# A change to a kernel

A Trainium2 kernel in raw Bass. Each change is traced through the code before it is run; then its result is given, and at the end why.

## The inputs

From the reference program:

~~~python
kernel_name = 'mk_gnn_resnorm_d4_gnn_r8_9682b7'
~~~

The reference program's inputs, by name, type and shape:

~~~text
x: float32 [12500, 128]
src: int32 [200000]
dst: int32 [200000]
L0_gnn_Wl1: float32 [128, 128]
L0_gnn_bl1: float32 [128]
L0_gnn_Wr1: float32 [128, 128]
L0_gnn_br1: float32 [128]
L0_gnn_att1: float32 [128]
L0_gnn_bias1: float32 [128]
L0_gnn_Wl2: float32 [128, 128]
L0_gnn_bl2: float32 [128]
L0_gnn_Wr2: float32 [128, 128]
L0_gnn_br2: float32 [128]
L0_gnn_att2: float32 [128]
L0_gnn_bias2: float32 [128]
L1_gnn_w_weight: float32 [128, 128]
L1_gnn_w_bias: float32 [128]
L1_gnn_a_weight: float32 [256]
L1_gnn_a_bias: float32 [1]
L1_gnn_trans_weight: float32 [128, 256]
L1_gnn_trans_bias: float32 [128]
L1_gnn_ln_gamma: float32 [128]
L1_gnn_ln_beta: float32 [128]
L2_gnn_W1: float32 [1, 256]
L2_gnn_b1: float32 [1]
L2_gnn_W2: float32 [128, 128]
L2_gnn_b2: float32 [128]
L2_gnn_w_ih: float32 [384, 128]
L2_gnn_w_hh: float32 [384, 128]
L2_gnn_b_ih: float32 [384]
L2_gnn_b_hh: float32 [384]
L3_gnn_W_src: float32 [128, 128]
L3_gnn_W_dst: float32 [128, 128]
L3_gnn_attn: float32 [8, 16]
L3_gnn_W_out: float32 [128, 128]
L3_gnn_b_out: float32 [128]
L3_gnn_gamma: float32 [128]
L3_gnn_beta: float32 [128]
~~~

## The kernel

This version passes the check below. Parts that the changes do not touch are left out, as marked.

~~~python
from contextlib import ExitStack
import concourse.bass as bass
from concourse import mybir
F32 = mybir.dt.float32
BF16 = mybir.dt.bfloat16
I32 = mybir.dt.int32
ALU = mybir.AluOpType
ACT = mybir.ActivationFunctionType
AX = mybir.AxisListType
P = 128
NEG = -1.0e30
SLOPE = 0.2
LN_EPS = 1e-5
G = 16
U = 4
PEEL = 2 * U
CH = 4
NCH = G // CH
# ... lines 19 to 26 left out
class Turn:
# ... lines 28 to 31 left out
    def slot(self, lag=0, slots=U):
        return (self.n - lag) % slots
# ... lines 34 to 37 left out
        self.sem, self.each, self.base = sem, each, base
    def at(self, it, k=0, lag=0):
        if isinstance(it, int):
            it = Turn(it)
        value = self.base + self.each * (it.n - lag) + k + 1
        if it.j is None:
            return (self.sem, value) if it.n >= lag else None
        return self.sem, it.j * (self.each * it.per) + value
# ... lines 46 to 48 left out
    def sem(self, it, lag=0):
        n = it if isinstance(it, int) else it.n
        return self.sems[(n - lag) % len(self.sems)]
    def at(self, it, lag=0):
        if isinstance(it, int):
            it = Turn(it)
        value = self.base + self.gain * ((it.n - lag) // len(self.sems) + 1)
        if it.j is None:
            return (self.sem(it, lag), value) if it.n >= lag else None
        return self.sem(it, lag), it.j * (self.gain * it.per // len(self.sems)) + value
# ... lines 59 to 66 left out
        sem = self.sem(name)
# ... lines 68 to 79 left out
        self.sem, self.n = sem, 0
# ... lines 81 to 86 left out
class On:
# ... lines 88 to 92 left out
    def hold_ge(self, point):
        if point is not None:
            self.eng.wait_ge(*point)
            if not isinstance(point[1], int):
                self.eng.sem_inc(self.anchor, 1)
# ... lines 98 to 116 left out
def build(nc, a, out):
# ... lines 118 to 122 left out
    S = SC * P
    NG = S // G
# ... lines 125 to 145 left out
    with ExitStack() as ctx:
# ... lines 147 to 150 left out
        bank = [ctx.enter_context(nc.psum_tensor(f"bank{n}", [P, 512], F32)) for n in range(8)]
        zeros = sb("zeros", [P, 6 * XW])
        ident = sb("ident", [P, P])
# ... lines 154 to 174 left out
        masked = sb("masked", [P, 2, P])
        seg_fwd = sb("seg_fwd", [P, P])
        seg_max = sb("seg_max", [P, P])
        run_max = sb("run_max", [P, P])
# ... lines 179 to 181 left out
        rescale = sb("rescale", [P, 2, P])
        decay_m = sb("decay_m", [P, P])
# ... lines 184 to 187 left out
        later = sb("later", [1, P])
# ... lines 189 to 262 left out
        def tile_set(k):
# ... lines 264 to 266 left out
            return dict(si=f(P, P).bitcast(I32), d=f(2 * P, P), s=f(3 * P, P),
                        rel=f(4 * P, P), sq=f(5 * P, P), sqi=f(6 * P, P).bitcast(I32), lo=f(7 * P, P),
                        st=f(20 * P, W1), hl=f(8 * P, 3 * P // 2).bitcast(BF16),
                        qi=f(12 * P, P).bitcast(I32), q=f(13 * P, P), r=f(14 * P, P), rr=f(15 * P, P),
                        rri=f(16 * P, P).bitcast(I32), rlo=f(17 * P, P), sl=f(18 * P, 2 * P).bitcast(BF16))
        def sp_prep(e, D):
            w = On(e, anchor)
            e.dma_start(ident[:, :], a["c_ident"]).then_inc(consts_in, 16)
# ... lines 275 to 284 left out
            for c in range(SC):
# ... lines 286 to 301 left out
                e.dma_start(step_tab[c * P:(c + 1) * P, :], t["st"]).then_inc(step_saved.sem(c), 16)
# ... lines 303 to 343 left out
        def pe_prep(e, D):
            w = On(e, anchor)
            e.wait_ge(consts_in, 16 * 6)
            for c in range(SC):
                w.wait_ge(key_spread.at(c))
                w.wait_ge(key_copied.at(c, lag=8))
                e.matmul(bank[c % 8][:, 0:P], kcol[:, c * P:(c + 1) * P], ident[:, :], start=True, stop=True
# ... lines 351 to 353 left out
            for c in range(SC):
# ... lines 355 to 360 left out
                e.transpose(bank[c % 2][:, 0:P], t["rel"], ident[:, :])
                e.transpose(bank[c % 2][:, P:2 * P], t["s"], ident[:, :])
                e.transpose(bank[c % 2][:, 2 * P:3 * P], t["q"], ident[:, :]).then_inc(tile_turned.sem, 1)
                if c == COLS_AT - 1:
                    w.wait_ge(edges_made.at(c - 1))
                    w.wait_ge(cols_made.at(0))
                    e.transpose(bank[COLS_AT % 2][0:3 * SC, 0:P], col3[:, :], ident[:, :]).then_inc(cols_turned.sem, 1)
# ... lines 368 to 441 left out
        def dve_prep_tile(e, c):
# ... lines 443 to 453 left out
            own.did(e.memset(t["st"][:, 0:P + 1], NEG))
            w.wait_ge(own.so_far())
            own.did(e.tensor_tensor(t["st"][:, 1:P], t["d"][:, 1:P], t["d"][:, 0:P - 1], ALU.not_equal))
            own.did(e.tensor_scalar(t["st"][:, P + 1:2 * P + 1], t["d"], t["d"][:, 0:1], NEG, ALU.not_equal, ALU.mult))
            own.did(e.tensor_copy(t["st"][:, 2 * P + 1:2 * P + 2], t["rel"][:, 0:1]))
            own.did(e.tensor_scalar(t["st"][:, 2 * P + 2:3 * P + 2], t["d"], t["d"][:, P - 1:P], NEG, ALU.not_equal, ALU.mult))
            w.wait_ge(own.so_far())
            e.tensor_scalar(t["st"][:, 1:P], t["st"][:, 1:P], NEG, None, ALU.mult).then_inc(step_made.sem, 1)
# ... lines 462 to 507 left out
        class Edges:
            def __init__(self, src_rows, heads, vector, saved):
# ... lines 510 to 518 left out
                four = lambda name: counts.events(name, NCH, NG)
# ... lines 520 to 522 left out
                self.gat = [counts.landing(f"rows_in_chunk{c}_slot", U, CH, NG) for c in range(NCH)]
                self.dist, self.side, self.edist = four("distances"), each("side_sums"), four("edge_distances")
                self.onehot_t = four("onehot_by_node")
                self.wide = heads > 1
# ... lines 527 to 530 left out
                if self.wide:
                    self.scaled, self.scaled_ones, self.half = four("scaled_rows"), four("scaled_ones"), one("old_sums_scaled")
                    self.later = one("maxima_of_later_steps")
                    self.later_row, self.run_first = one("later_maxima_row"), one("maxima_up_to_step")
                self.onehot_e = four("onehot_by_edge") if self.wide else each("weighted_onehot")
                self.block, self.acc = four("block_sums"), each("sums_added")
                self.to_steps, self.lasts, self.carried = one("logits_to_steps"), one("lasts_to_row"), one("carry_to_steps")
                self.to_edges, self.to_nodes = one("maxima_to_edges"), one("factors_to_nodes")
# ... lines 539 to 541 left out
                self.cin, self.run, self.drop, self.shifted = one("carry_in"), one("running_maxima"), one("drop"), one("shifted")
                self.less, self.factors = one("decay_less_one"), one("decay_by_node")
                self.masked = one("masked")
                self.zeroing, self.zeroed = [], None
            def w_last(self, it, lag, c):
                return self.onehot_e.at(it, c if self.wide else c * CH + CH - 1, lag)
# ... lines 548 to 551 left out
        def offsets(e, engine, it, lag, at, unit):
            _, v = nc.values_load_multi_w_load_instructions(
                row_sb[0:1, it.slot(lag), at:at + G].bitcast(I32), engines=[engine], min_val=0, max_val=(NB - 1) * unit,
                skip_runtime_bounds_check_because="the blocks are clamped to NB - 1 where the table is made")
            return v
        def sp_edges(e, L):
            w = On(e, anchor)
            def turn(it):
                u, i = it.slot(), it.number()
                w.hold_ge(L.acc.at(it, G - 1, lag=U))
                w.hold_ge(L.tab.at(it, lag=U))
                e.dma_start(edge_sb[:, u, :], edge_tab[bass.ds(i, 1), :, :].rearrange("o p k -> (o p) k")).then_inc(L.tab.sem(it), 16)
                e.dma_start(oh_rows[0:3, u, :], onehot_tab[:, bass.ds(i * (G * P), G * P)]).then_inc(L.tab.sem(it), 16)
                e.dma_start(row_sb[0:1, u, 0:L.rw], L.row_tab[bass.ds(i, 1), :]).then_inc(L.tab.sem(it), 16)
                for hd in range(L.heads):
                    e.dma_start(step_sb[hd * G:(hd + 1) * G, u, 0:L.SW], step_tab[bass.ds(i * G, G), 0:L.SW]).then_inc(L.tab.sem(it), 16)
                if it.j is None:
                    for table, z0, z1 in L.zeroing[it.n::PEEL]:
                        e.dma_start(table[z0 * P:z1 * P, :].rearrange("(p b) f -> p (b f)", p=P), zeros[:, 0:(z1 - z0) * XW]
                                    ).then_inc(L.zeroed, 16)
            turns(e, NG, 0, turn)
        def pool_edges(e, L):
            w = On(e, anchor)
            w.wait_ge(L.opened.at(0))
            def turn(it):
                u = it.slot()
                w.hold_ge(L.tab.at(it))
                for c in range(NCH):
                    w.hold_ge(L.block.at(it, c, lag=U))
                    for g in range(c * CH, (c + 1) * CH):
                        w.hold_ge(L.side.at(it, g - LEAD) if g >= LEAD else L.side.at(it, g + G - LEAD, lag=1))
                        e.indirect_dma_start(rows[:, u, g, 0:L.width], None, L.src_rows,
                                             bass.IndirectOffsetOnAxis(ap=edge_sb[:, u, g:g + 1].bitcast(I32), axis=0)
                                             ).then_inc(L.gat[c].sem(it), 16)
            turns(e, NG, 0, turn)
        def pe_edges(e, L):
            w = On(e, anchor)
            w.wait_ge(L.opened.at(0))
            RW = L.RW
            lt, st, rt_ = bank[6][0:RW, 0:P], bank[6][:, P:P + RW], bank[6][:, P:P + RW]
            y1, y2 = bank[6][0:1, 2 * P:2 * P + RW], bank[6][0:RW, 3 * P:3 * P + 1]
            y0, y3 = bank[6][0:1, 0:RW], bank[6][0:RW, 3 * P + 1:3 * P + 2]
            def distances(it, c, lag):
                if c == 0:
                    w.hold_ge(L.tab.at(it, lag=lag))
                w.wait_ge(L.onehot_t.at(it, c - 1, lag) if c else L.onehot_t.at(it, NCH - 1, lag + 1))
                e.matmul(bank[0][:, :], oh_w[:, :], oh_rows[:, it.slot(lag), c * CH * P:(c + 1) * CH * P],
                         start=True, stop=True).then_inc(L.dist.sem, 1)
            def side(it, c, at):
                w.wait_ge(L.onehot_t.at(it, c))
                if L.vector:
                    w.wait_ge(L.gat[c].at(it))
                    w.wait_ge(L.larger.at(it, c - 2) if c >= 2 else L.larger.at(it, c + 2, lag=1))
                elif c == 0:
                    w.wait_ge(L.score.at(it, lag=1))
                for k in range(CH):
                    g = c * CH + k
                    oh = oh_node(c)[:, k * P:(k + 1) * P]
                    if L.vector:
                        o = bank[2 + c % 2][:, k * P:(k + 1) * P]
                        e.matmul(o, oh, dst_flat[:, bass.ds(at[g], P)], start=True, stop=False)
                        e.matmul(o, ident[:, :], rows[:, it.slot(), g, 0:P], start=False, stop=True).then_inc(L.side.sem, 1)
                    else:
                        e.matmul(bank[2][:, g:g + 1], oh, dst_flat[:, bass.ds(at[g], 1)], start=True, stop=True).then_inc(L.side.sem, 1)
            def block_sums(it, g):
                if L.wide:
                    if g % CH == 0:
                        w.wait_ge(L.onehot_e.at(it, g // CH, lag=2))
                        w.wait_ge(L.scaled.at(it, g // CH, lag=2))
                        w.wait_ge(L.scaled_ones.at(it, g // CH, lag=2))
                else:
                    w.wait_ge(L.onehot_e.at(it, g, lag=2))
                if g % 2 == 0:
                    w.wait_ge(L.acc.at(it, g - 5, lag=2) if g >= 6 else L.acc.at(it, same_bank_last(g), lag=3))
                r = (xw[:, (g // CH) % 2, (g % CH) * AW:(g % CH) * AW + AW] if L.wide else rows[:, it.slot(2), g, 0:XW])
                ins = e.matmul(sum_bank(g)[:, (g % 2) * AW:(g % 2) * AW + L.aw], oh_e[:, g % 8, :], r,
                               start=True, stop=True)
                if g % CH == CH - 1:
                    ins.then_inc(L.block.sem, 1)
            def edge_distances(it, c, lag):
                w.wait_ge(L.w_last(it, lag, c - 1) if c else L.w_last(it, lag + 1, NCH - 1))
                for k in range(CH):
                    g = c * CH + k
# ... lines 635 to 640 stand in the diff
                    w.hold_ge(L.tab.at(it))
                    at = offsets(e, mybir.EngineType.PE, it, 0, G, P)
                    if not L.vector:
                        distances(it, 0, 0)
                for c in range(NCH):
                    if not L.vector and now and c + 1 < NCH:
                        distances(it, c + 1, 0)
                    if now:
                        side(it, c, at)
                    if L.vector and c < 2 and now:
                        distances(it, c + 2, 0)
                    if L.vector and c >= 2 and it.runs(-1, NG):
                        distances(it, c - 2, -1)
                    if L.wide and c == NCH - 1 and one:
# ... lines 655 to 668 stand in the diff
                            e.transpose(y0, seg_max[0:RW, 0:1], ident[0:RW, 0:RW])
                        e.transpose(y1, seg_max[0:RW, P - 1:P], ident[0:RW, 0:RW]).then_inc(L.lasts.sem, 1)
                    if one and c == 2:
                        w.hold_ge(L.cin_row.at(it, lag=1))
                        ins = e.transpose(y2, cin_row[:, 0:RW], ident[0:1, 0:1])
                        if L.wide:
# ... lines 675 to 686 stand in the diff
                        edge_distances(it, c + 1, 2)
            if L.vector:
                distances(Turn(0), 0, 0)
                distances(Turn(0), 1, 0)
            turns(e, NG, 2, turn, ahead=int(L.vector))
        def act_edges(e, L):
            w = On(e, anchor)
            w.wait_ge(L.opened.at(0))
            RW, heads, hw = L.RW, L.heads, L.hw
            def onehot_by_node(it, c, lag):
                w.wait_ge(L.dist.at(it, c, lag))
                w.wait_ge(L.side.at(it, c * CH + CH - 1, lag + 1))
                e.activation(oh_node(c), bank[0][:, :], ACT.Relu, bias=1.0, scale=-1.0).then_inc(L.onehot_t.sem, 1)
            def onehot_by_edge(it, c):
                w.wait_ge(L.edist.at(it, c, lag=2))
                if L.wide:
                    w.wait_ge(L.block.at(it, c - 2, lag=2) if c >= 2 else L.block.at(it, c + 2, lag=3))
                    s = c % 2 * CH
                    e.activation(oh_e[:, s:s + CH, :].rearrange("p s n -> p (s n)"), bank[7][:, :], ACT.Relu,
                                 bias=1.0, scale=-1.0).then_inc(L.onehot_e.sem, 1)
                    return
                if c == 0:
                    w.wait_ge(L.minus.at(it, lag=2))
                for g in range(c * CH, (c + 1) * CH):
                    w.wait_ge(L.block.at(it, c - 2, lag=2) if c >= 2 else L.block.at(it, c + 2, lag=3))
                    e.activation(oh_e[:, g % 8, :], bank[7][:, (g % CH) * P:(g % CH + 1) * P], ACT.Relu,
                                 bias=weight[:, it.slot(2, 2), g:g + 1], scale=minus_w[:, it.slot(2, 2), g:g + 1]
                                 ).then_inc(L.onehot_e.sem, 1)
            def scaled_ones(it, c):
                if c == 0:
                    w.wait_ge(L.exps.at(it, lag=2))
                w.wait_ge(L.block.at(it, c - 2, lag=2) if c >= 2 else L.block.at(it, c + 2, lag=3))
                e.copy(view(xw[:, c % 2, hw:], [(AW, CH), (hw + 1, heads)]),
                       view(weight[:, it.slot(2, 2), c * CH:(c + 1) * CH], [(1, CH), (G, heads)])).then_inc(L.scaled_ones.sem, 1)
            def turn(it):
                now, one, two = it.runs(0, NG), it.runs(1, NG), it.runs(2, NG)
                if now and not L.vector:
                    onehot_by_node(it, 0, 0)
                if two:
                    w.wait_ge(L.shifted.at(it, lag=2))
                    if L.wide:
                        w.wait_ge(L.scaled.at(it, NCH - 1, lag=3))
                        w.wait_ge(L.scaled_ones.at(it, NCH - 1, lag=3))
                    else:
                        w.wait_ge(L.onehot_e.at(it, G - 1, lag=3))
                    e.activation(weight[:, it.slot(2, 2), 0:RW], shifted[:, 0:RW], ACT.Exp).then_inc(L.exps.sem, 1)
                    w.wait_ge(L.exps.at(it, lag=2))
                    e.mul(minus_w[:, it.slot(2, 2), :], weight[:, it.slot(2, 2), 0:G], -1.0).then_inc(L.minus.sem, 1)
                    onehot_by_edge(it, 0)
                for c in range(NCH):
                    if two and L.wide:
                        scaled_ones(it, c)
                    if two and c:
                        onehot_by_edge(it, c)
                    if not L.vector and now and c + 1 < NCH:
                        onehot_by_node(it, c + 1, 0)
                    if now and L.vector:
                        w.wait_ge(L.side.at(it, c * CH + CH - 1))
                        w.wait_ge(L.summed.at(it, c - 2) if c >= 2 else L.summed.at(it, c + 2, lag=1))
                        e.mul(lrelu[:, c % 2, :], bank[2 + c % 2][:, :], SLOPE).then_inc(L.sloped.sem, 1)
                    if L.vector and c < 2 and now:
                        onehot_by_node(it, c + 2, 0)
                    if L.vector and c >= 2 and it.runs(-1, NG):
                        onehot_by_node(it, c - 2, -1)
                if one:
                    w.wait_ge(L.drop.at(it, lag=1))
                    e.activation(cin[0:RW, 2:3], cin[0:RW, 1:2], ACT.Exp).then_inc(L.decay.sem, 1)
            if L.vector:
                onehot_by_node(Turn(0), 0, 0)
                onehot_by_node(Turn(0), 1, 0)
            turns(e, NG, 2, turn, ahead=int(L.vector))
        def dve_edges(e, L):
            w = On(e, anchor)
            RW, heads, hw = L.RW, L.heads, L.hw
            hg = lambda x: x.rearrange("p (h g) -> p h g", h=heads)
            cv = lambda t, k: t[:, 0:heads * (G + 1)].rearrange("o (h k) -> o h k", h=heads)[:, :, k]
            lt, st, rt_ = bank[6][0:RW, 0:P], bank[6][:, P:P + RW], bank[6][:, P:P + RW]
            y1, y2 = bank[6][0:1, 2 * P:2 * P + RW], bank[6][0:RW, 3 * P:3 * P + 1]
            for point in L.saved:
                w.wait_ge(point)
            e.memset(rows[:, :, :, P:XW], 1.0)
            if L.wide:
# ... lines 769 to 790 left out
            def scaled_rows(it, c):
                if not (L.wide and it.runs(2, NG)):
# ... lines 793 to 796 left out
                e.tensor_tensor(view(xw[:, c % 2, :], [(AW, CH), (hw + 1, heads), (1, hw)]),
                                view(rows[:, it.slot(2), c * CH:(c + 1) * CH, :], [(XW, CH), (hw, heads), (1, hw)]),
                                view(weight[:, it.slot(2, 2), c * CH:(c + 1) * CH], [(1, CH), (G, heads), (0, hw)]),
                                ALU.mult).then_inc(L.scaled.sem, 1)
            def add_first(it, g, at):
                if not it.runs(2, NG) or L.wide and g:
# ... lines 803 to 807 left out
                if L.wide:
                    e.tensor_tensor(acc_tmp[:, g % 2, :].rearrange("p (h d) -> p h d", h=heads),
                                    old.rearrange("p (h d) -> p h d", h=heads),
                                    view(rescale[:, it.slot(2, 2), :], [(1, heads), (0, hw + 1)]), ALU.mult
# ... lines 812 to 814 left out
                e.scalar_tensor_tensor(old, old, rescale[:, it.slot(2, 2), g:g + 1], sum_bank(g)[:, (g % 2) * AW:(g % 2) * AW + L.aw],
                                       ALU.mult, ALU.add).then_inc(L.acc.sem, 1)
            def add_second(it, g, at):
                if not (L.wide and it.runs(2, NG)):
# ... lines 819 to 824 left out
            def turn(it):
                now, one, two = it.runs(0, NG), it.runs(1, NG), it.runs(2, NG)
                at = None
                s1 = it.slot(1)
# ... lines 829 to 831 left out
                if two:
                    w.hold_ge(L.tab.at(it, lag=2))
                    at = offsets(e, mybir.EngineType.DVE, it, 2, 0, AW)
                if two:
                    w.wait_ge(L.to_nodes.at(it, lag=2))
                    if L.wide:
                        e.tensor_scalar(rescale[:, it.slot(2, 2), 0:heads], view(st, [(G, heads)]), 1.0, None, ALU.add).then_inc(L.rescaled.sem, 1)
                    else:
                        e.tensor_scalar(rescale[:, it.slot(2, 2), 0:RW], st, 1.0, None, ALU.add).then_inc(L.rescaled.sem, 1)
                add_first(it, 0, at)
                if one:
                    w.wait_ge(L.to_steps.at(it, lag=1))
                    e.tensor_tensor_scan(seg_fwd[0:RW, :], step_sb[0:RW, s1, 0:P], lt, NEG, ALU.add, ALU.max).then_inc(L.fwd.sem, 1)
# ... lines 845 to 874 left out
                if one and L.wide:
                    w.wait_ge(L.lasts.at(it, lag=1))
                    e.tensor_tensor_scan(view(later[0:1, RW - 1:], [(-1, RW)]), view(row_sb[0:1, s1, L.FL0 + RW - 1:], [(-1, RW)]),
                                         view(bank[6][0:1, RW - 1:], [(-1, RW)]), NEG, ALU.add, ALU.max).then_inc(L.later.sem, 1)
# ... lines 879 to 886 left out
                if one and L.wide:
                    w.wait_ge(L.later.at(it, lag=1))
                    w.wait_ge(L.carried.at(it, lag=2))
                    e.tensor_tensor(hg(later_row[:, 0:RW])[:, :, 0:G - 1], hg(later[:, 0:RW])[:, :, 1:G],
# ... lines 891 to 897 left out
                if one:
                    w.wait_ge(L.carried.at(it, lag=1))
                    if L.wide:
# ... lines 901 to 904 left out
                if one:
                    w.wait_ge(L.cin.at(it, lag=1))
                    if L.wide:
                        e.scalar_tensor_tensor(seg_fwd[0:RW, :], step_sb[0:RW, s1, P + 1:2 * P + 1], cin[0:RW, 0:1],
                                               seg_max[0:RW, :], ALU.add, ALU.max).then_inc(L.run_first.sem, 1)
                    else:
                        e.scalar_tensor_tensor(run_max[0:RW, :], step_sb[0:RW, s1, P + 1:2 * P + 1], cin[0:RW, 0:1],
                                               seg_max[0:RW, :], ALU.add, ALU.max).then_inc(L.run.sem, 1)
                add_second(it, 9, at)
                if one and L.wide:
                    w.wait_ge(L.run_first.at(it, lag=1))
                    e.scalar_tensor_tensor(run_max[0:RW, :], step_sb[0:RW, s1, 2 * P + 2:3 * P + 2], cin[0:RW, 4:5],
                                           seg_fwd[0:RW, :], ALU.add, ALU.max).then_inc(L.run.sem, 1)
                times_att(it, 2)
                if one:
                    w.wait_ge(L.run.at(it, lag=1))
                    e.tensor_tensor(cin[0:RW, 1:2], cin[0:RW, 0:1], run_max[0:RW, 0:1], ALU.subtract).then_inc(L.drop.sem, 1)
# ... lines 922 to 926 left out
                if one:
                    w.wait_ge(L.to_edges.at(it, lag=1))
                    w.wait_ge(L.exps.at(it, lag=2))
                    e.tensor_tensor(shifted[:, 0:RW], masked[:, it.slot(1, 2), 0:RW], rt_, ALU.subtract).then_inc(L.shifted.sem, 1)
# ... lines 931 to 937 left out
                if one:
                    w.wait_ge(L.less.at(it, lag=1))
                    e.tensor_scalar(decay_m[0:RW, :], iota[0:RW, :], step_sb[0:RW, s1, 2 * P + 1:2 * P + 2],
                                    cin[0:RW, 3:4], ALU.is_equal, ALU.mult).then_inc(L.factors.sem, 1)
# ... lines 942 to 948 left out
                if now:
                    u = it.slot()
                    if L.vector:
                        w.wait_ge(L.summed.at(it, NCH - 1))
                    else:
                        w.wait_ge(L.side.at(it, G - 1))
                        for c in range(NCH):
# ... lines 956 to 962 left out
                    e.tensor_tensor(hg(masked[:, it.slot(0, 2), 0:RW]), hg(logit[:, 0:RW]),
                                    view(edge_sb[:, u, 2 * G:], [(0, heads), (1, G)]), ALU.add).then_inc(L.masked.sem, 1)
            long_turns(e, NG, 2, turn, 4 * U)
            w.wait_ge(L.acc.at(NG - 1, G - 1))
        class Sources:
            def __init__(self, free, saved):
# ... lines 969 to 977 left out
                four = lambda name: counts.events(name, NCH, NG)
# ... lines 979 to 988 left out
                self.score, self.leaky, self.masked = one("scores"), one("scores_sloped"), one("masked")
# ... lines 990 to 1001 left out
        def sp_sources(e, S_):
            w = On(e, anchor)
            w.wait_ge(S_.open.at(0, U - 1))
            def turn(it):
                u, i = it.slot(), it.number()
                w.hold_ge(S_.block.at(it, G - 1, lag=U))
                w.hold_ge(S_.same_made.at(it, G - 1, lag=U))
                w.hold_ge(S_.aim_f.at(it, lag=U))
                w.hold_ge(S_.tab.at(it, lag=U))
# ... lines 1011 to 1015 left out
        def pool_sources(e, S_):
# ... lines 1017 to 1020 left out
            def turn(it):
                if not it.runs(1, NG):
                    return
                for g in range(G):
                    k = g % NSUM
                    if g % 2 == 0:
                        w.hold_ge(S_.ready.at(it, g // 2, lag=1))
                    w.hold_ge(S_.scattered(it, k, g // NSUM - G // NSUM))
                    e.indirect_dma_start(scatter_s[k], bass.IndirectOffsetOnAxis(ap=S_.target[:, it.slot(1), g:g + 1], axis=0),
                                         S_.summed[:, g % 8, :], None, compute_op=ALU.add).then_inc(S_.into[k], 16)
            turns(e, NG, 1, turn)
        def pe_sources(e, S_):
# ... lines 1033 to 1036 left out
            def turn(it):
                now, one = it.runs(0, NG), it.runs(1, NG)
                u, v = it.slot(), it.slot(1)
                if now:
                    w.hold_ge(S_.tab.at(it))
                    at = offsets(e, mybir.EngineType.PE, it, 0, 0, AW)
                for c in range(NCH):
# ... lines 1044 to 1048 left out
                    if now:
                        w.wait_ge(S_.onehot_t.at(it, c - 1) if c else S_.onehot_t.at(it, NCH - 1, lag=1))
# ... lines 1051 to 1061 left out
                    if now:
# ... lines 1063 to 1070 left out
                        for h in (2 * c, 2 * c + 1):
                            w.hold_ge(S_.onehot_t.at(it, c))
                            w.hold_ge(S_.kept.at(it, h - 2) if h >= 2 else S_.kept.at(it, h + 6, lag=1))
# ... lines 1074 to 1079 left out
        def act_sources(e, S_):
# ... lines 1081 to 1084 left out
            def turn(it):
                now, one = it.runs(0, NG), it.runs(1, NG)
                u = it.slot()
                for c in range(NCH):
                    if now:
# ... lines 1090 to 1093 left out
                        w.wait_ge(S_.found.at(it, c - 1) if c else S_.found.at(it, NCH - 1, lag=1))
# ... lines 1095 to 1111 left out
                if now:
                    w.wait_ge(S_.masked.at(it))
                    w.wait_ge(S_.same_made.at(it, G - 1, lag=2))
                    e.activation(weight[:, it.slot(0, 2), 0:G], logit[:, 0:G], ACT.Exp).then_inc(S_.exps.sem, 1)
            turns(e, NG, 1, turn)
        def dve_sources(e, S_):
# ... lines 1118 to 1121 left out
            def turn(it):
                now, one = it.runs(0, NG), it.runs(1, NG)
                u, v = it.slot(), it.slot(1)
                for c in range(NCH):
                    if one:
# ... lines 1127 to 1129 left out
                        for g in range(c * CH, (c + 1) * CH):
                            w.wait_ge(S_.block.at(it, g - 8, lag=1) if g >= 8 else S_.block.at(it, g + 8, lag=2))
                            e.tensor_scalar(S_.same[:, g % 8, :], bank[2][:, (g % CH) * P:(g % CH + 1) * P],
                                            edge_sb[:, v, 3 * G + g:3 * G + g + 1], weight[:, it.slot(1, 2), g:g + 1],
# ... lines 1134 to 1151 left out
                if now:
# ... lines 1153 to 1160 left out
                    e.tensor_tensor(logit[:, 0:G], logit[:, 0:G], edge_sb[:, u, 2 * G:3 * G], ALU.add).then_inc(S_.masked.sem, 1)
# ... lines 1162 to 1238 left out
        def turn_nodes(e, src3, first_bank, sem):
            for q, (lo, hi) in enumerate(HALVES):
                for k in range(lo, hi):
                    ins = e.transpose(bank[first_bank + q][:, (k - lo) * P:(k - lo + 1) * P], src3[:, k, :], ident[:, :])
# ... lines 1243 to 1514 left out
        bias_b3 = flat3(masked).bitcast(BF16)[:, 0:2 * P]
# ... lines 1516 to 1574 left out
        def pe_dense3(e, D):
            w = On(e, anchor)
            w.wait_ge(D.params.at(0))
            for k in range(3):
                e.transpose(bank[k][:, 0:P], wcol(9 + k), ident[:, :]).then_inc(D.weights_turned.sem, 1)
# ... lines 1580 to 1706 left out
        recip_all, minus_recip, no_edges = dst_score[:, :], masked[:, 0, 0:NB], logit[:, 0:NB]
# ... lines 1708 to 1754 left out
        def pe_dense4(e, D):
# ... lines 1756 to 1777 left out
            for k in range(6):
                e.transpose(bank[k][:, 0:P], wcol(WEIGHT_PLACE[k]), ident[:, :]).then_inc(D.weights_turned.sem, 1)
# ... lines 1780 to 1931 left out
        bias_b5 = flat3(masked).bitcast(BF16)[:, 0:P]
# ... lines 1933 to 1979 left out
        def pe_dense5(e, D):
            w = On(e, anchor)
            w.wait_ge(D.params.at(0))
            for t in range(NBT):
# ... lines 1984 to 1990 left out
                for q, (lo, hi) in enumerate(HALVES):
                    o = bank[4 + 2 * (t % 2) + q][:, 0:(hi - lo) * P]
                    e.matmul(o, ones_rows[0:65, :], view(bias_rows5[0:65, :], [(0, hi - lo), (1, P)]), start=True, stop=False)
                    ins = e.matmul(o, ident[:, :], node5(t)[:, lo:hi, :], start=False, stop=False)
# ... lines 1995 to 2165 left out
    arrays.update(x=x, src=src, dst=dst)
# ... lines 2167 to 2184 left out
~~~

## The check

Each version is built for the chip and then run in the instruction-level simulator with its race detector on. The run must end, and the outputs must be finite and agree with the reference within bounds. A version can fail by a data race, a semaphore race, a deadlock, NaN or inf, wrong values, a read of memory that it has not written, or a refusal by the build. The simulator fills memory that was never written with NaN and refuses most reads of bytes that still belong to an earlier tile.

## Change 1, to the kernel above

~~~diff
--- before.py
+++ after.py
@@ -635,6 +635,17 @@
                     ins = e.matmul(bank[7][:, k * P:(k + 1) * P], oh_rows[:, it.slot(lag), g * P:(g + 1) * P], oh_w[:, :],
                                    start=True, stop=True)
                 ins.then_inc(L.edist.sem, 1)
+            def logits_to_steps(it):
+                w.hold_ge(L.masked.at(it, lag=1))
+                if L.wide:
+                    w.hold_ge(L.later.at(it, lag=2))
+                e.transpose(lt, masked[:, it.slot(1, 2), 0:RW], ident[:, :]).then_inc(L.to_steps.sem, 1)
+            def maxima_to_edges(it):
+                w.hold_ge(L.run.at(it, lag=1))
+                e.transpose(rt_, run_max[0:RW, :], ident[0:RW, 0:RW]).then_inc(L.to_edges.sem, 1)
+            def factors_to_nodes(it):
+                w.hold_ge(L.factors.at(it, lag=2))
+                e.transpose(st, decay_m[0:RW, :], ident[0:RW, 0:RW]).then_inc(L.to_nodes.sem, 1)
             def turn(it):
                 now, one, two = it.runs(0, NG), it.runs(1, NG), it.runs(2, NG)
                 if now:
@@ -655,14 +666,17 @@
                         edge_distances(it, 0, 1)
                     if L.wide and c < NCH - 1 and two:
                         edge_distances(it, c + 1, 2)
+                    if L.wide and one and c == 0:
+                        logits_to_steps(it)
+                    if L.wide and two and c == 0:
+                        factors_to_nodes(it)
+                    if L.wide and one and c == NCH - 1:
+                        maxima_to_edges(it)
                     if two:
                         for g in range(c * CH, (c + 1) * CH):
                             block_sums(it, g)
-                    if one and c == 0:
-                        w.hold_ge(L.masked.at(it, lag=1))
-                        if L.wide:
-                            w.hold_ge(L.later.at(it, lag=2))
-                        e.transpose(lt, masked[:, it.slot(1, 2), 0:RW], ident[:, :]).then_inc(L.to_steps.sem, 1)
+                    if not L.wide and one and c == 0:
+                        logits_to_steps(it)
                     if one and c == 1:
                         w.hold_ge(L.back.at(it, lag=1))
                         if L.wide:
@@ -675,12 +689,10 @@
                             w.hold_ge(L.later_row.at(it, lag=1))
                             ins = e.transpose(y3, later_row[:, 0:RW], ident[0:1, 0:1])
                         ins.then_inc(L.carried.sem, 1)
-                    if one and c == 3:
-                        w.hold_ge(L.run.at(it, lag=1))
-                        e.transpose(rt_, run_max[0:RW, :], ident[0:RW, 0:RW]).then_inc(L.to_edges.sem, 1)
-                    if two and c == 0:
-                        w.hold_ge(L.factors.at(it, lag=2))
-                        e.transpose(st, decay_m[0:RW, :], ident[0:RW, 0:RW]).then_inc(L.to_nodes.sem, 1)
+                    if not L.wide and one and c == NCH - 1:
+                        maxima_to_edges(it)
+                    if not L.wide and two and c == 0:
+                        factors_to_nodes(it)
                     if not L.wide and c == NCH - 1 and one:
                         edge_distances(it, 0, 1)
                     if not L.wide and c < NCH - 1 and two:
~~~

### Trace

1. The diff, hunk by hunk.
   - Hunk 1 adds three closures in `pe_edges`. `logits_to_steps` writes `lt` = `bank[6][0:RW, 0:P]` and increments `to_steps`. `maxima_to_edges` writes `rt_` = `bank[6][:, P:P+RW]` and increments `to_edges`. `factors_to_nodes` writes `st`, the same columns as `rt_`, and increments `to_nodes`. Their waits and operands equal those of the removed blocks.
   - Hunk 2: for `L.wide`, logits (c=0), factors (c=0) and maxima (c=NCH-1) are issued before the chunk's `block_sums`. Otherwise logits stay after them.
   - Hunk 3: for non-wide layers, maxima and factors stay after the sums.

2. Non-wide layers. NCH = 16/4 = 4, so `c == NCH - 1` is the old `c == 3`. At c=0 the order is sums, logits, factors. At c=3 it is sums, maxima. The instruction stream is identical to the old one.

3. New names. `lt`, `st`, `rt_` and `RW` are defined at the top of `pe_edges`, before the closures. Each transpose still goes from SBUF to PSUM with an fp32 `ident`, and the shapes are unchanged. No operand is new, so there is nothing fresh for the build to refuse.

4. Wide, c=0, turn n=0: `one` and `two` are false, so nothing moved runs. Turn 1: only logits runs. It holds `masked.at(it, lag=1)`, group 0, and `later.at(it, lag=2)`, which is None because n < lag. DVE makes masked(0) at the end of its turn 0, which needs side sums of turn 0 only. No wait leads back to turn 1's sums, and there are none at that point.

5. Turn 2 and a middle turn n, c=0. Can PE now block on something that needs `block_sums(n, 0..3)`? Logits needs masked(n-1) and later(n-2), both from DVE turn n-1. Factors needs factors(n-2), also from DVE turn n-1. DVE turn n-1 consumes blocks of group n-3, which PE issued in its turn n-1. The moved transposes therefore depend only on the preceding turn. DVE in turn n waits for `to_nodes` before `add_first(it, 0)`, so the earlier transpose releases it earlier.

6. Last turns. At n=NG, `one` and `two` hold, and masked(NG-1) was made in turn NG-1. At n=NG+1 only `two` holds: factors(NG-1) comes from DVE turn NG, and maxima is not issued. Each closure still increments once per group, NG in all, so every threshold keeps its meaning, loop turns included.

7. Waits that used to stand before factors. `block_sums` 0..3 waited on `onehot_e.at(it, 0, lag=2)`, `scaled`, `scaled_ones` and `acc` of lag 3. Does the write of `st` still follow DVE's read of `rt_` in `shifted`, made in turn n-1? The wide `edge_distances(it, 1, 2)` stands just above the moved block. It waits on `w_last(it, 2, 0)` = `onehot_e.at(it, 0, lag=2)`. ACT increments that after its own `w.wait_ge(L.shifted.at(it, lag=2))`. Hence the read of `rt_` is complete before PE writes `st`, without the sums.

8. The same question for `lt`. Turn n-1's scan reads `lt`, and its row 0, columns 0:RW, is later overwritten by `y0`. The y0 transpose followed `hold_ge(L.back...)` in turn n-1. The last printed reader of y0 is the `later` scan, and logits still carries `hold_ge(L.later.at(it, lag=2))`. Any further scan in the omitted DVE lines cannot be checked.
   For a conflict on the bank as a whole, `shifted` is also ordered by step 7 when `two` holds. In turn 1 no `shifted` has yet run.

9. Relative order inside bank 6 at c=0: logits, then factors, as before. DVE waits for `to_nodes` before reading `st`. The Trainium skill's TensorE page says matmuls start and complete in program order, so both writes have landed by then. The next bank-6 write, at c=1, keeps its place after sums 4..7, whose g=6 waits on acc(it, 1). That follows rescale's read.

10. Wide, c=3: maxima now precedes sums 12..15. Is there a cycle? PE waits for run(n-1), made in DVE turn n. DVE's printed work before it includes `add_second(it, 9, at)`, which needs block 2 (g = 8..11). Block 2 is posted at g=11, in c=2. Its own requirement, at g=10, is acc(it, 5). The next add index is at most 10 or 11, still chunk 2. `carried` is issued at c=2. Lines 845 to 904 are partly left out. The printed order puts add 9 ahead of `run`, and nothing printed asks for block 3.

11. Through ACT: `scaled_ones(it, 3)` and `onehot_by_edge(it, 3)` need block(it, 1) and edist 3, which is issued at c=2. The `edge_distances(it, 0, 1)` that stands ahead of maxima at c=3 waits for onehot_e(it, 3, lag=2), met the same way. ACT's `lrelu` for c=3 needs side 15, and `onehot_by_node(it, 1, -1)` needs distances(1, -1). PE issues both ahead of maxima. No edge reaches the delayed sums.

12. Waits on `acc` lost before maxima: acc(it, 7) at g=12 and acc(it, 9) at g=14. Was `st`'s read by `rescale` guarded by them alone? At g=6 PE already waited on acc(it, 1), and g=10 on acc(it, 5). Those adds follow the one of g=0, which consumes `rescale`, whose increment is `rescaled`; the exact wait lies in the omitted lines 803 to 807. DVE's increments come in its queue order in any case, and acc(it, 1) was already waited on before the old position.
    The reads of y2 and y3 produce the cin columns, and `run` is computed from cin[0:1] and, through cin[4:5], from the second carry. `hold_ge(L.run...)` covers them.

13. SBUF side: `decay_m`, `run_max` and `masked` are read earlier than before on PE. Their producers are still waited on by the same holds, and the overwriting DVE writes come later in DVE order, behind `to_nodes`, `to_edges` or `to_steps`. An earlier read cannot break write-after-read. The delayed sums of chunk 3 read `xw` and `oh_e`, whose reuse waits on `block`, which is still posted after them.

14. Weighing. The riskiest new access is the wide `factors_to_nodes` write of `bank[6][:, P:P+RW]` ahead of the sums. It is closed by `w.wait_ge(L.w_last(it, lag, c - 1) ...)` in `edge_distances(it, 1, 2)`. The second risk is a cycle at c=3, which the printed order of add 9 before `run` speaks against. The forecast is that the version passes.

Verdict before the run: it passes the check (chance of passing: 90 in 100).

### Result

The version passed the check.

## Why change 1 passed

A near version failed with a data race:

~~~text
PsumBankConflict: PSUM bank conflict (core 0): DVE READ(bank6) and the earlier PE WRITE(bank6) both use PSUM bank 6, partitions 0-31, and nothing orders them: the earlier instruction is PE instruction #29951 and engine DVE is only synchronized with PE instructions through #29946.
Prior Instruction I-61109 :  PE Matmult wait:S[maxima_of_later_steps]>=1 out=[dt.float32@bank6_set:[[512, 128], [1, 128]]] in=[dt.float32@ident_set:[[128, 128], [1, 128]], dt.float32@masked_set+128:[[256, 128], [1, 128]]] start_tensor_calc=True stop_tensor_calc=True is_transpose=True tile_size=(128, 128) tile_position=(0, 0)  update:S[logits_to_steps]++1
[cut]
~~~

From that version to this one:

~~~diff
--- before.py
+++ after.py
@@ -636,4 +636,9 @@
                                    start=True, stop=True)
                 ins.then_inc(L.edist.sem, 1)
+            def logits_to_steps(it):
+                w.hold_ge(L.masked.at(it, lag=1))
+                if L.wide:
+                    w.hold_ge(L.later.at(it, lag=2))
+                e.transpose(lt, masked[:, it.slot(1, 2), 0:RW], ident[:, :]).then_inc(L.to_steps.sem, 1)
             def maxima_to_edges(it):
                 w.hold_ge(L.run.at(it, lag=1))
@@ -662,4 +667,6 @@
                     if L.wide and c < NCH - 1 and two:
                         edge_distances(it, c + 1, 2)
+                    if L.wide and one and c == 0:
+                        logits_to_steps(it)
                     if L.wide and two and c == 0:
                         factors_to_nodes(it)
@@ -669,9 +676,6 @@
                         for g in range(c * CH, (c + 1) * CH):
                             block_sums(it, g)
-                    if one and c == 0:
-                        w.hold_ge(L.masked.at(it, lag=1))
-                        if L.wide:
-                            w.hold_ge(L.later.at(it, lag=2))
-                        e.transpose(lt, masked[:, it.slot(1, 2), 0:RW], ident[:, :]).then_inc(L.to_steps.sem, 1)
+                    if not L.wide and one and c == 0:
+                        logits_to_steps(it)
                     if one and c == 1:
                         w.hold_ge(L.back.at(it, lag=1))
~~~

In wide layers `logits_to_steps(it)` now stands ahead of `factors_to_nodes(it)`, and both ahead of `block_sums`. Both transposes write bank 6: `lt` from column 0, `st` from column P. In turn n DVE waits for `L.to_nodes.at(it, lag=2)` and then reads `st` for `rescale`.

The deciding rule is that this wait orders DVE only behind PE work issued up to the factors transpose. The message states it: DVE "is only synchronized with PE instructions through #29946". The PSUM page adds that two engines must not touch one bank and quadrant together, even at different columns.

The near version issued factors, then sums 0..3, then logits. The four sums and the logits transpose make five instructions, so #29946 is likely the factors transpose and #29951 the logits one. The message shows the latter writing bank 6, waiting for `maxima_of_later_steps` >= 1 and incrementing `logits_to_steps`. That threshold fits turn 2, the first with both. The DVE read is likely the `rescale` read of `st`.

The old kernel also had logits before factors, both after the sums. Non-wide layers keep that order. Matmuls complete in program order by the TensorE page, so `to_nodes` covers logits too.

On a chip. No chip run of this version is shown, and a pass in the simulator leaves that open.

The trace in hindsight. Step 9 decided it: "logits, then factors, as before", with DVE waiting for `to_nodes` and matmuls completing in order. Step 14 ranks another access first, the write of `st` against the `shifted` read, and leaves the logits write against the `rescale` read unranked. Steps 8, 10 and 12 lean on left-out DVE lines; "at most 10 or 11" in step 10 is a guess. The pass settles in the simulator the doubts about a further reader of `y0` and a cycle at c=3.

To carry over. When PE transposes that share a PSUM bank and quadrant are moved past each other, check for each reader on another engine that its engine's waits, earlier ones included, cover the last write to that bank and quadrant issued before its read, not only the write of the columns it reads.
